# A change to a kernel

A Trainium2 kernel in raw Bass. Each change is traced through the code before it is run; then its result is given, and at the end why.

## The inputs

From the reference program:

~~~python
kernel_name = 'mk_xattn_seq_d2_seqx_r2_98df86'
~~~

The reference program's inputs, by name, type and shape:

~~~text
x: float32 [16, 256, 512]
ctx_1024: float32 [16, 256, 512]
mask_BxSxS2_bk0: bool [16, 256, 256]
L0_xattn_qn_w: float32 [512]
L0_xattn_qn_b: float32 [512]
L0_xattn_cn_w: float32 [512]
L0_xattn_cn_b: float32 [512]
L0_xattn_n2_w: float32 [512]
L0_xattn_n2_b: float32 [512]
L0_xattn_q_w: float32 [512, 512]
L0_xattn_kv_w: float32 [512, 1024]
L0_xattn_proj_w: float32 [512, 512]
L0_xattn_proj_b: float32 [512]
L0_xattn_fc1_w: float32 [512, 2048]
L0_xattn_fc1_b: float32 [2048]
L0_xattn_fc2_w: float32 [2048, 512]
L0_xattn_fc2_b: float32 [512]
L1_xattn_Wq1: float32 [16, 512, 32]
L1_xattn_Wk1: float32 [16, 512, 32]
L1_xattn_Wv1: float32 [16, 512, 32]
L1_xattn_Wq2: float32 [16, 512, 32]
L1_xattn_Wk2: float32 [16, 512, 32]
L1_xattn_Wv2: float32 [16, 512, 32]
L1_xattn_ln1_g: float32 [512]
L1_xattn_ln1_b: float32 [512]
L1_xattn_ln2_g: float32 [512]
L1_xattn_ln2_b: float32 [512]
L1_xattn_ln3_g: float32 [512]
L1_xattn_ln3_b: float32 [512]
L1_xattn_fc1_w: float32 [512, 512]
L1_xattn_fc1_b: float32 [512]
L1_xattn_fc2_w: float32 [512, 512]
L1_xattn_fc2_b: float32 [512]
~~~

## The kernel

This version passes the check below. Parts that the changes do not touch are left out, as marked.

~~~python
import math
from contextlib import ExitStack
import numpy as np
import concourse.bass as bass
from concourse import mybir
F32 = mybir.dt.float32
F32R = mybir.dt.float32r
BF16 = mybir.dt.bfloat16
I32 = mybir.dt.int32
U8 = mybir.dt.uint8
ALU = mybir.AluOpType
ACT = mybir.ActivationFunctionType
AX_X = mybir.AxisListType.X
P = 128
B, S, C = 16, 256, 512
H = 16
DH = C // H
KC = C // P
HC = P // DH
TT = S // P
# ... lines 21 to 26 left out
UNITS = KC * TT * 2
# ... lines 28 to 32 left out
class Chain:
# ... lines 34 to 41 left out
    def done(self, ins):
        ins.then_inc(self.sem, 1)
        self.k += 1
# ... lines 45 to 70 left out
SLOT = 16 * KB
# ... lines 72 to 76 left out
        self.nc, self.kind, self.at, self.end = nc, kind, start, start + size
# ... lines 78 to 86 left out
        self.ident = r("ident", [P, P])
# ... lines 88 to 114 left out
def attention_phase(nc, kind, x_src, ctx_src, mask_src, dst, mats, vecs, common, last):
    masked_ctx, causal, cross = kind == "mask", kind == "causal", kind == "cross"
    lengths = not masked_ctx
    two = not causal
    NP = 4 if two else 2
    NM = len(mats)
    by_quads = causal
    LOADS = IT * QUADS
    normed_at = [nc.dram_tensor(f"mask_normed_{n}", [B, S, C], F32).ap() for n in ("rows", "context")
                 ] if masked_ctx else []
    masked_at = nc.dram_tensor("cross_masked_context", [B, S, C], F32).ap() if cross else None
    def spread(i):
        return causal or i < 3
    def squares(b):
        return (causal and not (isinstance(b, int) and b == 0)
                or masked_ctx and not (isinstance(b, int) and b == 0)
# ... lines 131 to 133 left out
    ident, keep = common.ident, common.keep
    key, own_head, ones = common.key, common.own_head, common.ones
    rest = room(REST, 75 * KB)
    SLOTS = {"mask": (0, 1, 2, 3), "causal": (2, 0, 4), "cross": (5, 6, 7, 0, 2)}[kind]
    W = [room(SLOT * i, SLOT)(f"w{m}", [P, 2, KC, C], F32R) for m, i in enumerate(SLOTS)]
    if masked_ctx:
        x_in = rest("x_in", [P, TT, C])
        c_in = rest("c_in", [P, TT, C])
# ... lines 142 to 150 left out
        V = r("v", [P, TT, H, DH])
        z32 = r("z32", [P, KC, S])
        probT = room(5 * SLOT, SLOT)("probT", [P, 8, 512])
        r = room(6 * SLOT, SLOT)
        zT = [r(f"zT_{part}", [P, KC, S], F32R) for part in ("hi", "lo")]
        res = r("res", [P, TT, C])
        p_bias = r("p_bias", [P, C])
        r = room(7 * SLOT, SLOT)
        stage = r("stage", [P, KC, C])
        mask = r("mask", [P, TT, S])
        m_in = r("m_in", [P, TT, S], U8)
        OT = r("ot", [P, 2 * S])
        rs32 = r("rs32", [P, TT, 2 * HC, DH])
        wcol = r("wcol", [P, 4, KC])
        sums = r("sums", [P, KC // 2, TT, 2 * HC])
        low = r("low", [P, 4, TT])
        rs = r("rs", [P, TT, 2 * HC])
# ... lines 168 to 172 left out
        raw = [probT[:, 0:4, :], probT[:, 4:8, :], prob[:].rearrange("p u t s -> p u (t s)"), stage[:]]
    else:
        xT = [rest(f"xT_{part}", [P, KC, S], F32R) for part in ("hi", "lo")]
        probT = rest("probT", [P, 8, 512])
        prob = rest("prob", [P, 4, TT, S])
        x_in = rest("x_in", [P, TT, C])
        z = rest("z", [P, TT, C])
        res = rest("res", [P, TT, C])
# ... lines 181 to 190 stand in the diff
            x_quads = [r("x_by_quads0", [P, QUADS, P])]
# ... lines 192 to 198 stand in the diff
        big = r("big", [P, TT])
        m_next = r("m_next", [P, TT])
        m_cur = r("m_cur", [P, TT])
        n_norms = 2 if cross else 1
        minus_mean = [r(f"minus_mean{i}", [P, TT]) for i in range(n_norms)]
# ... lines 204 to 206 left out
    if causal:
        cT = xT
        g_rep = r("g_rep", [P, C])
        b_rep = r("b_rep", [P, C])
        tri = r("tri", [P, 3 * P])
        t32.append(r("t32_1", [P, 2, S]))
        raw = [room(REST + at * KB, 8 * KB)(f"raw{i}", [P, KC, C])[:] for i, at in enumerate((44, 52, 36))]
    if cross:
# ... lines 215 to 217 left out
        x_quads.append(r("x_by_quads1", [P, QUADS, P]))
# ... lines 219 to 222 left out
        g_rep = r("g_rep", [P, C])
        b_rep = r("b_rep", [P, C])
        f2b = r("f2b", [P, C])
        g3 = r("g3", [P, C])
        r = room(REST + 44 * KB, 31 * KB)
        stage = r("stage", [P, KC, C])
        raw = [stage[:]] + [r(f"raw{i}", [P, KC, C])[:] for i in (1, 2)]
        raw += raw[0:2]
        c_in = r("c_in", [P, TT, C])
        b3 = r("b3", [P, C])
# ... lines 233 to 238 left out
    where = dict(zip(
        {"mask": ("SC0", "SC1", "SC2", "SC3", "PT", "O", "W0", "W1"),
         "causal": ("SC0", "SC1", "W1", "O", "SC2", "SC3", "W0", "PT"),
         "cross": ("SC0", "SC1", "W0", "O", "SC2", "SC3", "W1", "PT")}[kind],
        banks(nc, kind, {
            "mask": ("scores0", "scores1", "scores2", "scores3", "probsT", "attended", "work0", "work1"),
            "causal": ("scores0", "scores1", "work1", "attended", "scores2", "scores3", "work0", "probsT"),
            "cross": ("scores0", "scores1", "work0", "attended", "scores2", "scores3", "work1", "probsT")}[kind])))
    SC = [where[f"SC{i}"] for i in range(HC)]
    PT, O, W0, W1 = where["PT"], where["O"], where["W0"], where["W1"]
    HALF = C // 2
    T_BANK = (W1, O) if causal else (SC[2], SC[3], SC[2], SC[3])
# ... lines 251 to 254 left out
    def turned_rows(b, k):
        if squares(b):
            return t32[k // 2][:, k % 2] if masked_ctx else t32[k][:]
        return t_bank(b, k)[:].rearrange("p (c t) -> p c t", c=2)
    def project_bank(b, t):
        return SC[2 + t] if isinstance(b, int) and b == B else W1
    QK_BANK = W1 if cross else W0
    V_BANK = W0 if cross else W1
# ... lines 263 to 269 stand in the diff
        if masked_ctx:
            return [(wcol[q * QUAD:(q + 1) * QUAD, i, :],
                     v.rearrange("(i k) q -> i k q", i=QUAD)[:, :, q:q + 1].rearrange("i k o -> i (k o)"))
                    for i, v in enumerate(vecs[0:4]) for q in range(QUADS)]
        out = [(g_rep[:], vecs[0].partition_broadcast(P)), (b_rep[:], vecs[1].partition_broadcast(P))]
        if cross:
# ... lines 276 to 279 left out
    WIDTH = (P, S) if causal else (S, S)
    FROM = (0, P) if causal else (0, S)
    def sync(sp):
        def load_rows(b, first=False):
            if not first:
                if masked_ctx and (not isinstance(b, int) or b > 1):
# ... lines 286 to 298 left out
        def rows_by_quads(b):
            if not isinstance(b, int) or b > 2:
                hold(sp, s["t_ps"], NP * (b - 1) + 2, s)
            for t in range(TT):
                at = x_src[bass.ds(b, 1), t * P:(t + 1) * P]
                for q in range(QUADS):
                    sp.dma_start(x_quads[t][q * QUAD:(q + 1) * QUAD],
                                 at[:, :, q * P:(q + 1) * P].rearrange("o (a j) c -> j (o a) c", j=QUAD)
# ... lines 307 to 337 left out
        def store(b):
            hold(sp, s["out_ready"], b + 1, s)
            sp.dma_start(tokens(dst, b), (res if masked_ctx else y)[:]).then_inc(stored, IT)
# ... lines 341 to 344 left out
        def load_vecs():
            for to, frm in where_vecs():
                sp.dma_start(to, frm, allow_slow_non_contiguous=masked_ctx).then_inc(s["vec_loaded"], IT)
# ... lines 348 to 449 left out
    def gpsimd(pool):
        def constants():
# ... lines 452 to 456 left out
            pool.affine_select(out=by_head, in_=by_head, compare_op=ALU.is_ge, fill=0.0, base=0,
                               pattern=[[-DH, HC], [0, DH]], channel_multiplier=1).then_inc(s["head_chain"], 1)
            pool.wait_ge(s["head_chain"], 2)
            pool.affine_select(out=by_head, in_=by_head, compare_op=ALU.is_ge, fill=0.0, base=DH - 1,
                               pattern=[[DH, HC], [0, DH]], channel_multiplier=-1).then_inc(s["head_chain"], 1)
# ... lines 462 to 464 left out
        if masked_ctx:
            pool.memset(ident[:], 0.0).then_inc(s["pool_chain"], 1)
# ... lines 467 to 487 left out
        def gain(b, k):
            hold(pool, s["t_ps"], NP * b + k + 1, s)
            at = 2 * (k // 2)
# ... lines 491 to 501 left out
        def add_bias(b):
            pool.wait_ge(s["res_loaded"], IT * b)
            for t in range(TT):
                pool.tensor_tensor(res[:, t], res[:, t], p_bias[:], ALU.add).then_inc(s["res_biased"], 1)
# ... lines 506 to 527 left out
        def residual(b, res=res):
            hold(pool, s["post_ps"], 2 * b, s)
            for t in range(TT):
                pool.tensor_tensor(res[:, t], res[:, t], g_rep[:], ALU.mult).then_inc(s["res_gained"], 1)
# ... lines 532 to 547 left out
        def last_gain(b):
            gain, shift = (g3, b3) if cross else (g_rep, b_rep)
            for t in range(TT):
                pool.tensor_tensor(y[:, t], y[:, t], gain[:], ALU.mult).then_inc(s["gained"], 1)
# ... lines 552 to 622 left out
        if masked_ctx:
# ... lines 624 to 627 left out
            pool.tensor_tensor(first_bias[:], minus_mean[:, 0:TT], rstd[:, 0:TT], ALU.mult).then_inc(s["first_rstd"], 1)
# ... lines 629 to 631 left out
            for t in range(TT):
                pool.tensor_scalar(c_in[:, t], c_in[:, t], minus_mean[:, TT + t:TT + t + 1],
                                   rstd[:, TT + t:TT + t + 1], ALU.add, ALU.mult).then_inc(s["x_ready"], 2)
# ... lines 635 to 653 left out
        if masked_ctx:
# ... lines 655 to 658 left out
        if lengths:
# ... lines 660 to 666 left out
    def scalar(act):
        def matrix_hi(i, quarters=range(KC)):
            act.wait_ge(s[f"stage_loaded{i}"], IT)
            for k in quarters:
                act.activation(W[i][:, 0, k], raw[i][:, k], ACT.Copy, scale=-SCALE if i == 0 else 1.0
                               ).then_inc(s["w_hi_done"], 1)
        def turned(b, k):
            act.wait_ge(s["t_ps"], NP * b + k + 1)
            if masked_ctx:
                at = 2 * (k // 2)
                for i in range(2):
                    ch = 2 * (k % 2) + i
                    ins = act.activation(t32[k // 2][:, k % 2, i, :], turned_rows(b, k)[:, i], ACT.Identity,
                                         scale=wcol[:, at, ch:ch + 1], bias=wcol[:, at + 1, ch:ch + 1])
                ins.then_inc(s["t_act"], 1)
                return
            if causal and k == 1 and (not isinstance(b, int) or b > 0):
                act.wait_ge(s["v_ps"], 2 * b)
            to = (xT if k < 2 else cT)[0][:, 2 * (k % 2):2 * (k % 2) + 2, :]
            act.activation(to, turned_rows(b, k), ACT.Copy).then_inc(s["t_hi"], 1)
        def qk(b, c):
# ... lines 688 to 694 left out
            act.activation(QK[:, c % 2, 1:3, :], G[:].rearrange("p (a s) -> p a s", a=2), ACT.Copy
                           ).then_inc(s["qk_hi"], 1)
        def values(b, h):
            act.wait_ge(s["v_ps"], 2 * b + h + 1)
            if not isinstance(b, int) or b > 0:
                act.wait_ge(s["av_done"], KC * b - (0 if h else 2))
            act.activation(V[:, :, h * H // 2:(h + 1) * H // 2, :],
                           V_BANK[:].rearrange("p (t h d) -> p t h d", t=TT, d=DH), ACT.Copy
                           ).then_inc(s["v_ready"], 1)
        def exps(b, u):
            act.wait_ge(s["masked"], UNITS * b + u + 1)
            c, h = u // HC, u % HC
            for qt in range(TT):
# ... lines 708 to 715 stand in the diff
            act.wait_ge(s["pt_ready"], UNITS * b + u + 1)
            if u % HC == 0 and (c >= 2 or not isinstance(b, int) or b > 0):
                act.wait_ge(s["av_done"], KC * b + c - 1)
            n = sum(WIDTH)
            act.activation(probT[:, u % 8, 0:n], PT_BANK[u % HC][:, 0:n], ACT.Copy).then_inc(s["copied"], 1)
# ... lines 721 to 735 stand in the diff
                for i in range(2):
                    ch = 2 * p + i
                    ins = act.activation(x2T[0][:, ch, :], POST_BANK[p][:, i * S:(i + 1) * S], ACT.Identity,
                                         scale=gb_col[:, 0, ch:ch + 1])
            else:
                act.wait_ge(s["z_done"], KC * (b - 1) + 2 * p + 3)
                if p == 0 and (not isinstance(b, int) or b > 1):
                    act.wait_ge(s["proj_ps"], TT * (b - 1))
                ins = act.activation(zT[0][:, 2 * p:2 * p + 2, :], z32[:, 2 * p:2 * p + 2, :], ACT.Copy)
            ins.then_inc(s["post_hi"], 1)
        def last_relu(b):
            for m in range(KC):
                act.wait_ge(s["f1_ps"], 2 * (b - 1) + m + 1)
                act.activation(h32[:, m, :], END_BANK[m][:, 0:S], ACT.Relu, bias=f1c[:, m:m + 1]
                               ).then_inc(s["f1_act"], 1)
        def relu(b, p):
            act.wait_ge(s["f1_ps"], 2 * (b - 1) + p + 1)
            act.wait_ge(s["bias_done"], 1)
            for i in range(2):
                m = 2 * p + i
                ins = act.activation(h32[:, m, :], (W0 if p else W1)[:, i * S:(i + 1) * S], ACT.Relu,
                                     bias=f1c[:, m:m + 1])
# ... lines 758 to 923 left out
        def cross_turn(b, prev, cur, nxt):
# ... lines 925 to 931 left out
            if cur:
# ... lines 933 to 941 left out
                if not prev:
                    act.wait_ge(last["z_done"], KC * B + 1)
# ... lines 944 to 1013 left out
        if masked_ctx:
            act.wait_ge(s["first_rstd"], 2)
            for t in range(TT):
                act.activation(x_in[:, t], x_in[:, t], ACT.Identity, scale=rstd[:, t:t + 1],
                               bias=first_bias[:, t:t + 1]).then_inc(s["first_ready"], 1)
# ... lines 1019 to 1076 left out
    def vector(dve):
        head = {"mask": 6, "causal": 13, "cross": 14}[kind]
        per = {"mask": 4, "causal": 17, "cross": 23}[kind]
        chain = Chain(dve, s["chain"], head, per)
# ... lines 1081 to 1121 left out
        def front(b):
            dve.wait_ge(s["x_loaded"], IT * (b + 1))
            if masked_ctx and isinstance(b, int) and b == 0:
                for i, sem in enumerate((s["first_var"], s["var_ready"])):
                    if i:
                        dve.wait_ge(s["c_loaded"], IT)
                    both = slice(TT * i, TT * (i + 1))
# ... lines 1129 to 1136 left out
                    dve.tensor_scalar(minus_mean[:, both], mv[:, both, 0], -1.0, None, ALU.mult)
                    dve.tensor_scalar(rstd[:, both], mv[:, both, 1], EPS, None, ALU.add).then_inc(sem, 1)
            elif masked_ctx:
# ... lines 1140 to 1142 left out
                chain.done(ins)
# ... lines 1144 to 1146 left out
                chain.done(ins)
                chain.wait()
                dve.tensor_scalar(minus_mean[:], mv[:, :, 0], -1.0, None, ALU.mult)
                dve.tensor_scalar(rstd[:], mv[:, :, 1], EPS, None, ALU.add).then_inc(s["var_ready"], 1)
            else:
                chain.done(dve.tensor_reduce(big[:], x_in[:], AX_X, ALU.max, apply_absolute_value=True))
        def rows_seen(b):
            chain.wait()
            largest = common.largest[:, bass.ds(b * TT, TT)] if causal else big[:]
            dve.tensor_scalar(m_next[:], largest, 0.0, None, ALU.not_equal).then_inc(s["x_seen"], 1)
        def turned(b, k):
            dst_t = (xT if k < 2 else cT)
            sl = slice(2 * (k % 2), 2 * (k % 2) + 2)
            if masked_ctx:
# ... lines 1161 to 1172 left out
            G = QK_BANK
            dve.wait_ge(s["qk_hi"], KC * b + c + 1)
            dve.tensor_tensor(QK[:, r, 0:4:3, :], G[:].rearrange("p (a s) -> p a s", a=2),
                              QK[:, r, 1:3, :].bitcast(F32), ALU.subtract).then_inc(s["qk_lo"], 1)
        def cuts(b, c):
# ... lines 1178 to 1185 stand in the diff
            chain.done(dve.reciprocal(nan0[:, one], lens[:, one]))
            chain.wait()
            dve.tensor_scalar(nan0[:, one], nan0[:, one], 0.0, None, ALU.mult).then_inc(s["nan_done"], 1)
        def mask_floats(b):
            dve.wait_ge(s["m_loaded"], IT * (b + 1))
            if not isinstance(b, int) or b > 0:
                dve.wait_ge(s["masked"], UNITS * b)
            dve.tensor_scalar(mask[:], m_in[:], F32_MAX, None, ALU.mult).then_inc(s["m_ready"], 1)
        def minima(b, c, heads=range(HC)):
            for h in heads:
                masks_and_minima(b, HC * c + h)
        def masks_and_minima(b, u):
            c, h = u // HC, u % HC
            if masked_ctx and u == 0:
# ... lines 1200 to 1206 left out
            else:
                for qt in range(TT):
                    at = slice(FROM[qt], FROM[qt] + WIDTH[qt])
                    extra = tri[:, at] if causal else mask[:, qt, :]
                    ins = dve.tensor_tensor_reduce(SC[h][:, at], SC[h][:, at], extra, 1.0, F32_MAX, ALU.add,
                                                   ALU.min, low[:, u % 4, qt:qt + 1])
            ins.then_inc(s["masked"], 1)
        def over_sums(b, p):
            dve.wait_ge(s["exp_done"], UNITS * b + 2 * HC * (p + 1))
            chain.done(dve.reciprocal(rs[:], sums[:, p]))
            chain.wait()
            dve.tensor_copy(rs32[:], rs[:].unsqueeze(3).to_broadcast([P, TT, 2 * HC, DH])).then_inc(s["rs_done"], 1)
        def normed(b, p):
            dve.wait_ge(s["z_ps"], 2 * b + p + 1)
# ... lines 1221 to 1236 stand in the diff
            chain.done(ins)
            chain.wait()
            dve.tensor_scalar(minus_mean[i][:], mv[:, :, 0], -1.0, None, ALU.mult)
            dve.tensor_scalar(rstd[i][:], mv[:, :, 1], EPS, None, ALU.add).then_inc(s["lnvar"], 1)
        def normed_rows(b, res=res):
            dve.wait_ge(s["lnrstd"], 2 * (b - 1) + 1)
            for t in range(TT):
                ins = dve.tensor_scalar(res[:, t], res[:, t], minus_mean[0][:, t:t + 1], rstd[0][:, t:t + 1],
                                        ALU.add, ALU.mult)
            ins.then_inc(s["res_done"], 1)
        def shift_through():
            dve.wait_ge(s["bias_ps"], 2)
            dve.tensor_tensor(f1c[:, 0:2], W1[:, 0:2], f1b[:, 0:2], ALU.add)
            dve.tensor_tensor(f1c[:, 2:4], W0[:, 2:4], f1b[:, 2:4], ALU.add).then_inc(s["bias_done"], 1)
        def add_z(b):
            dve.wait_ge(s["res_loaded"], IT * b)
            dve.wait_ge(s["z_done"], KC * b + 1)
            for t in range(TT):
                ins = dve.tensor_tensor(res[:, t], res[:, t], z[:, t], ALU.add)
            chain.done(ins)
        def row_stats():
# ... lines 1258 to 1260 left out
            chain.done(ins)
            chain.hold(s)
        def post_lo(b, p):
            dve.wait_ge(s["post_hi"], 2 * (b - 1) + p + 1)
            if cross:
                for i in range(2):
                    ch = 2 * p + i
                    ins = dve.scalar_tensor_tensor(out=x2T[1][:, ch, :], in0=POST_BANK[p][:, i * S:(i + 1) * S],
                                                   scalar=gb_col[:, 0, ch:ch + 1],
                                                   in1=x2T[0][:, ch, :].bitcast(F32), op0=ALU.mult,
# ... lines 1271 to 1275 left out
        def project(b, t):
# ... lines 1277 to 1279 left out
            dve.tensor_tensor(res[:, t], project_bank(b, t)[:], res[:, t], ALU.add).then_inc(s["proj_read"], 1)
# ... lines 1281 to 1283 left out
        def hidden_parts(b, p):
            sl = slice(2 * p, 2 * p + 2)
# ... lines 1286 to 1290 left out
        def fed(b, t):
# ... lines 1292 to 1295 left out
            dve.tensor_tensor(y[:, t], W0[:], f2b[:], ALU.add).then_inc(s["proj_read"], 1)
            dve.wait_ge(s["proj_read"], TT * (b - 1) + t + 2)
            chain.done(dve.scalar_tensor_tensor(out=y[:, t], in0=y[:, t], scalar=m0[:, t:t + 1],
                                                in1=res[:, t], op0=ALU.mult, op1=ALU.add))
            chain.wait()
            chain.done(dve.bn_stats(stats[:, t, :], y[:, t]))
# ... lines 1302 to 1304 left out
        def rows_kept(b):
            chain.done(dve.tensor_copy(m_cur[:], m_next[:]))
# ... lines 1307 to 1309 left out
        def mask_turn(b, prev, cur, nxt, after=True):
# ... lines 1311 to 1376 left out
                dve.sem_inc(s["chain"], 2)
# ... lines 1378 to 1460 left out
        def cross_turn(b, prev, cur, nxt, after):
# ... lines 1462 to 1491 left out
            if cur:
                attended(b, 0)
# ... lines 1494 to 1506 left out
            if prev:
                chain.done(dve.tensor_copy(m0[:], keep[:, bass.ds((b - 1) * TT, TT)]))
# ... lines 1509 to 1520 left out
            if cur:
                attended(b, 1)
# ... lines 1523 to 1536 left out
            if cur:
                attended(b, 2)
# ... lines 1539 to 1544 left out
                fed(b, 1)
            else:
                matrix_lo(4, (2, 3))
            if nxt:
                qk_lo(b + 1, 1)
            if prev and nxt:
# ... lines 1551 to 1559 stand in the diff
            dve.wait_ge(s["z_done"], KC * (B - 1) + c1 + 1)
            for t in range(TT):
                ins = dve.tensor_tensor(x_in[:, t, c0 * P:c1 * P], x_in[:, t, c0 * P:c1 * P], z[:, t, c0 * P:c1 * P],
                                        ALU.add)
            chain.done(ins)
            chain.wait()
            for t in range(TT):
                for c in range(c0, c1):
                    ins = dve.bn_stats(last_stats[:, t, c, :], x_in[:, t, c * P:(c + 1) * P])
            chain.done(ins)
            chain.wait()
# ... lines 1571 to 1578 stand in the diff
            chain.done(ins)
            chain.wait()
            chain.done(dve.tensor_scalar(minus_mean[0][:], mv[:, :, 0], -1.0, None, ALU.mult))
            dve.tensor_scalar(rstd[0][:], mv[:, :, 1], EPS, None, ALU.add).then_inc(s["end_var"], 1)
            chain.wait()
            dve.wait_ge(s["end_var"], 1)
            ln_var(b - 1, 1)
            dve.wait_ge(s["end_rstd"], 1)
            for t in range(TT):
                ins = dve.tensor_scalar(x_in[:, t], x_in[:, t], minus_mean[0][:, t:t + 1], rstd[0][:, t:t + 1],
                                        ALU.add, ALU.mult)
# ... lines 1590 to 1600 left out
            for t in range(TT):
                ins = dve.scalar_tensor_tensor(out=x_in[:, t], in0=f2b[:], scalar=m0[:, t:t + 1], in1=x_in[:, t],
                                               op0=ALU.mult, op1=ALU.add)
            chain.done(ins)
            chain.wait()
            for t in range(TT):
                dve.wait_ge(s["proj_ps"], TT * (b - 1) + t + 1)
                chain.done(dve.scalar_tensor_tensor(out=c_in[:, t], in0=SC[t][:], scalar=m0[:, t:t + 1],
                                                    in1=x_in[:, t], op0=ALU.mult, op1=ALU.add))
                chain.wait()
                chain.done(dve.bn_stats(stats[:, t, :], c_in[:, t]))
                chain.wait()
                chain.done(dve.bn_aggr(mv[:, t, :], stats[:, t, :]))
                chain.wait()
                dve.tensor_scalar(rstd[1][:, t:t + 1], mv[:, t, 1:2], EPS, None, ALU.add).then_inc(s["tail_var"], 1)
                chain.done(dve.scalar_tensor_tensor(out=c_in[:, t], in0=c_in[:, t], scalar=mv[:, t, 0:1],
                                                    in1=g3[:], op0=ALU.subtract, op1=ALU.mult))
            chain.wait()
            for t in range(TT):
                dve.wait_ge(s["tail_rstd"], t + 1)
                dve.scalar_tensor_tensor(out=c_in[:, t], in0=c_in[:, t], scalar=rstd[1][:, t:t + 1], in1=b3[:],
                                         op0=ALU.mult, op1=ALU.add).then_inc(s["tail_ready"], 1)
        def turn(b, prev=True, cur=True, nxt=True, after=True):
# ... lines 1624 to 1629 left out
            else:
                yield from mask_turn(b, prev, cur, nxt, after) if masked_ctx else causal_turn(b, prev, cur, nxt)
        dve.sem_inc(s["z_done"], 1)
        dve.sem_inc(s["proj_read"], 1)
        if masked_ctx:
# ... lines 1635 to 1716 left out
    def tensor(pe):
        def turn_over(b, k):
# ... lines 1719 to 1728 left out
            for i in range(2):
                ch = 2 * (k % 2) + i
                for t in range(TT):
                    tile = (src[:, t].rearrange("p (f k) -> p k f", k=KC)[:, ch] if spread(0)
                            else src[:, t, ch * P:(ch + 1) * P])
                    ins = pe.transpose(t_bank(b, k)[:, i * S + t * P:i * S + (t + 1) * P], tile, ident[:])
# ... lines 1735 to 1750 left out
        def energies0(b, c):
# ... lines 1752 to 1757 left out
            if c == 1 and isinstance(b, int) and b == 0:
                pe.wait_ge(s["len_ready"], 1)
            for n, (a, p) in enumerate(PASSES):
                ins = pe.matmul(PT[:, 0:S], Q0[:, a, :], QK[:, c % 2, 2 + p, :], start=(n == 0), stop=(n == 2))
            ins.then_inc(s["e0_ps"], 1)
        def scores(b, c):
# ... lines 1764 to 1766 left out
            if lengths:
                pe.wait_ge(s["cut_ready"], n)
            if c > 0 or not isinstance(b, int) or b > 0:
                pe.wait_ge(s["exp_done"], UNITS * b + HC * c)
                pe.wait_ge(s["copied"], UNITS * b + HC * c - 2)
            for qt in range(TT):
                at = slice(FROM[qt], FROM[qt] + WIDTH[qt])
                for m, (a, p) in enumerate(PASSES):
                    for h in range(HC):
                        own = slice(h * DH, (h + 1) * DH)
                        ins = pe.matmul(SC[h][:, at], QK[own, r, 1 - a, qt * P:(qt + 1) * P],
                                        QK[own, r, 2 + p, 0:WIDTH[qt]], start=(m == 0),
                                        stop=(masked_ctx and m == 2))
                if lengths:
                    for h in range(HC):
                        own = slice(h * DH, (h + 1) * DH)
                        ins = pe.matmul(SC[h][:, at], ones[own, :], cut[own, r, 0:WIDTH[qt]],
                                        start=False, stop=True)
            ins.then_inc(s["s_ready"], 1)
        def turn_probs(b, u):
            n = UNITS * b + u + 1
            h = u % HC
            pe.wait_ge(s["exp_done"], n)
            if h == 3:
                pe.wait_ge(s["copied"], n - 1)
            at = 0
            for kt in range(TT):
                for qt in range(TT):
                    if kt * P < WIDTH[qt]:
                        ins = pe.transpose(PT_BANK[h][:, at:at + P], prob[:, u % 4, qt, kt * P:(kt + 1) * P],
                                           ident[:])
                        at += P
            ins.then_inc(s["pt_ready"], 1)
# ... lines 1800 to 1829 stand in the diff
            for i in range(2):
                for qt in range(TT):
                    ins = pe.transpose(O[:, i * S + qt * P:i * S + (qt + 1) * P],
                                       rs32[:, qt, HC * i:HC * (i + 1)].rearrange("p h d -> p (h d)"), ident[:])
            ins.then_inc(s["z_ps"], 1)
        def post_turn(b, p, res=res):
            src = res
            for i in range(2):
                for t in range(TT):
                    ch = 2 * p + i
                    ins = pe.transpose(POST_BANK[p][:, i * S + t * P:i * S + (t + 1) * P],
                                       src[:, t, ch * P:(ch + 1) * P], ident[:])
# ... lines 1842 to 1862 left out
        def cross_end(b):
            turn_probs(b, -1)
            attend(b, -1)
            attended(b, -1)
# ... lines 1867 to 1903 left out
                    pe.wait_ge(s["t_lo"], t_lo + k // 2 + 1)
                for n, (a, c) in enumerate(PASSES):
                    ins = pe.matmul(out, lhs(k, a), rhs(k, c), start=(k == 0 and n == 0),
                                    stop=(k == KC - 1 and n == len(PASSES) - 1))
            return ins
# ... lines 1909 to 1916 stand in the diff
            turn_sums(b, -1)
            project(b, 1, 0)
            pe.wait_ge(s["post_lo"], 2 * b)
            project(b, 0, 1)
            project(b, 1, 1)
# ... lines 1922 to 1929 stand in the diff
            turn_probs(b, 0)
            turn_probs(b, 1)
            if prev:
                turn_sums(b, -1)
            turned_free(b, 0)
            turn_probs(b, 2)
            pe.wait_ge(s["v_ready"], 2 * b + 1)
# ... lines 1937 to 1950 left out
            if prev:
                pe.wait_ge(s["post_lo"], 2 * b)
                pe.wait_ge(s["v_ready"], 2 * b + 2)
                project(b, 0, 0)
                project(b, 0, 1)
            turn_probs(b, 7)
# ... lines 1957 to 1964 stand in the diff
            turn_probs(b, 8)
            turn_probs(b, 9)
            turn_sums(b, 0)
            turned_free(b, 2)
            turn_probs(b, 10)
# ... lines 1970 to 1995 left out
            if nxt:
                if prev:
                    pe.wait_ge(s["proj_read"], TT * b + 1)
                else:
                    pe.wait_ge(s["v_ready"], 2 * b + 2)
# ... lines 2001 to 2005 left out
        def causal_turn(b, prev, cur, nxt):
# ... lines 2007 to 2012 left out
            if prev:
                attend(b, -1)
            if not cur:
                yield ROOM
                yield ROOM
                attended(b, -1)
# ... lines 2019 to 2025 left out
            if prev:
                attended(b, -1)
            keys(b, 2, 1)
            pe.wait_ge(s["len_ready"], KC * b + 2)
            turn_probs(b, 2)
            pe.wait_ge(s["v_ready"], 2 * b + 1)
# ... lines 2032 to 2049 left out
            pe.wait_ge(s["len_ready"], KC * b + 3)
# ... lines 2051 to 2077 left out
            pe.wait_ge(s["len_ready"], KC * b + 4)
# ... lines 2079 to 2099 left out
            if nxt:
                keys(b + 1, 1, 1)
                pe.wait_ge(s["len_ready"], KC * (b + 1) + 1)
# ... lines 2103 to 2107 left out
        def cross_turn(b, prev, cur, nxt):
# ... lines 2109 to 2127 left out
            if cur:
                values(b, 0, 1)
                pe.wait_ge(s["len_ready"], KC * b + 2)
# ... lines 2131 to 2136 left out
            if cur:
                if not prev:
                    pe.wait_ge(last["z_done"], KC * B + 1)
# ... lines 2140 to 2152 left out
            if cur:
                pe.wait_ge(s["v_ready"], 2 * b + 1)
                values(b, 1, 0)
                pe.wait_ge(s["len_ready"], KC * b + 3)
# ... lines 2157 to 2162 left out
            if prev:
# ... lines 2164 to 2169 left out
                pe.wait_ge(s["z_done"], KC * b + 2 if cur else KC * B + 1)
# ... lines 2171 to 2192 left out
            if prev:
                if cur:
                    pe.wait_ge(s["v_ready"], 2 * b + 2)
# ... lines 2196 to 2198 left out
            else:
                pe.wait_ge(s["v_ready"], 2 * b + 2)
                shift_through(1)
            if cur:
                attended(b, 1)
                pe.wait_ge(s["len_ready"], KC * b + 4)
# ... lines 2205 to 2240 left out
            if nxt:
                keys(b + 1, 1)
                pe.wait_ge(s["len_ready"], KC * (b + 1) + 1)
# ... lines 2244 to 2293 left out
        if cross:
            pe.wait_ge(last["v_ready"], 2 * B)
# ... lines 2296 to 2317 left out
            pe.wait_ge(last["copied"], UNITS * (B - 1) + 12)
# ... lines 2319 to 2322 left out
            pe.wait_ge(s["len_ready"], 1)
            yield OPENING
            pe.wait_ge(last["exp_done"], UNITS * B)
            pe.wait_ge(last["copied"], UNITS * B - 2)
# ... lines 2327 to 2333 left out
            pe.wait_ge(last["copied"], UNITS * B)
# ... lines 2335 to 2353 left out
def mlp_phase(nc, x_src, dst, normed, w1, w2, n_w, n_b, b1, b2, common, last):
# ... lines 2355 to 2376 left out
    ident = common.ident
    F1, TB, ACC = [], [], []
    for n, bank in enumerate(banks(nc, "mlp", ("acc2", "acc3", "turned0", "turned1", "acc0", "acc1", "f1_0", "f1_1"))):
# ... lines 2380 to 2441 left out
    def gpsimd(pool):
# ... lines 2443 to 2445 left out
        def residual(b, first=False):
# ... lines 2447 to 2449 left out
            for t in range(NT):
                pool.tensor_tensor(y[:, t], x[:, t], b2r[:], ALU.add).then_inc(s["x_biased"], 1)
# ... lines 2452 to 2465 left out
    def scalar(act):
        def matrix_hi(i, quarters=range(4)):
            act.wait_ge(s[f"stage_loaded{i % 2}"], IT * (i // 2 + 1))
            for k in quarters:
                act.activation(part_of(0, i)[:, k, :], stage[:, i % 2, k, :], ACT.Copy).then_inc(s["w_hi"], 1)
        def turned(b, k):
# ... lines 2472 to 2474 left out
            act.activation(xT32[:, k % 2, :], TB[k % 2][:], ACT.Identity, scale=ncol[:, 0, k:k + 1],
                           bias=ncol[:, 1, k:k + 1]).then_inc(s["t_act"], 1)
        def gelu(b, m):
            act.wait_ge(s["f1_ps"], MH * b + m + 1)
            act.activation(h32[:, m % 2, :], F1[m % 2][:], ACT.Gelu, bias=b1col[:, m:m + 1]).then_inc(s["gelu"], 1)
# ... lines 2480 to 2529 left out
    def vector(dve):
        dve.sem_inc(s["acc_read"], 1)
        def norm(b):
# ... lines 2533 to 2541 left out
            dve.tensor_scalar(rstd[:], mv[:, :, 1], EPS, None, ALU.add).then_inc(s["var_ready"], 1)
# ... lines 2543 to 2643 left out
    def tensor(pe):
# ... lines 2645 to 2663 left out
        def down(b, m, first=False):
# ... lines 2665 to 2667 left out
            for t in range(NT):
                if first and m == 0:
                    if t == 0:
                        pe.wait_ge(last["copied"], HC * KC * B)
                    elif t == 1:
                        pe.wait_ge(last["z_done"], KC * B + 1)
# ... lines 2674 to 2789 left out
~~~

## The check

Each version is built for the chip and then run in the instruction-level simulator with its race detector on. The run must end, and the outputs must be finite and agree with the reference within bounds. A version can fail by a data race, a semaphore race, a deadlock, NaN or inf, wrong values, a read of memory that it has not written, or a refusal by the build. The simulator fills memory that was never written with NaN and refuses most reads of bytes that still belong to an earlier tile.

## Change 1, to the kernel above

~~~diff
--- before.py
+++ after.py
@@ -181,10 +181,10 @@
         r = room(3 * SLOT, SLOT)
         QK = r("qk_parts", [P, 2, 4, S], F32R)
         V = r("v", [P, TT, H, DH])
-        OT = r("ot", [P, S])
-        sums = r("sums", [P, KC, TT, HC])
+        OT = [r("ot0", [P, S])]
+        sums = r("sums", [P, KC // 2, TT, 2 * HC])
         low = r("low", [P, 4, TT])
-        rs = r("rs", [P, TT, HC])
+        rs = r("rs", [P, TT, 2 * HC])
         if causal:
             t32 = [r("t32_0", [P, 2, S])]
         if cross:
@@ -192,7 +192,7 @@
         r = room(SLOT, SLOT)
         y = r("y", [P, TT, C])
         Q0 = r("q0", [P, 2, P], F32R)
-        flags = r("flags", [P, S])
+        OT.append(r("ot1", [P, S]))
         cut = r("cut", [P, 2, S], F32R)
         lens = r("lens", [P, KC])
         nan0 = r("nan0", [P, KC])
@@ -263,7 +263,6 @@
     POST_BANK = (W1, O) if cross else (SC[2], O)
     PT_BANK = (SC[0], SC[1], PT, PT)
     END_BANK = (W0, PT, SC[2], SC[3])
-    Oz = O[:, S:2 * S].rearrange("p (t h d) -> p t h d", t=TT, h=HC)
     s = Signals(nc, kind)
     stored = common.s[f"{kind}_stored"]
     def where_vecs():
@@ -708,8 +707,7 @@
                 w = WIDTH[qt]
                 ins = act.activation(prob[:, u % 4, qt, 0:w], SC[h][:, FROM[qt]:FROM[qt] + w], ACT.Exp,
                                      bias=low[:, u % 4, qt:qt + 1], scale=-1.0,
-                                     accum_out=(sums[:, c // 2, qt, HC * (c % 2) + h:HC * (c % 2) + h + 1]
-                                                if masked_ctx else sums[:, c, qt, h:h + 1]))
+                                     accum_out=sums[:, c // 2, qt, HC * (c % 2) + h:HC * (c % 2) + h + 1])
             ins.then_inc(s["exp_done"], 1)
         def copy(b, u):
             c = u // HC
@@ -721,15 +719,13 @@
         def pair_kept(b, p):
             act.wait_ge(s["av_done"], KC * b + 2 * p + 2)
             act.activation(OT[:], O[:], ACT.Copy).then_inc(s["ot_done"], 1)
-        def attended(b, c):
-            n = KC * b + c + 1
-            act.wait_ge(s["av_done"], n)
-            if lengths:
-                act.wait_ge(s["nan_done"], n)
-                ins = act.activation(OT[:], O[:, 0:S], ACT.Identity, bias=nan0[:, c % KC:c % KC + 1])
-            else:
-                ins = act.activation(OT[:], O[:, 0:S], ACT.Copy)
-            ins.then_inc(s["ot_done"], 1)
+        def attended(b, c, n=1):
+            act.wait_ge(s["av_done"], KC * b + c + n)
+            act.wait_ge(s["nan_done"], KC * b + c + n)
+            for i in range(n):
+                at = S * ((c + i) % 2)
+                act.activation(OT[(c + i) % 2][:], O[:, at:at + S], ACT.Identity,
+                               bias=nan0[:, (c + i) % KC:(c + i) % KC + 1]).then_inc(s["ot_done"], 1)
         def post_hi(b, p):
             if cross:
                 act.wait_ge(s["post_ps"], 2 * (b - 1) + p + 1)
@@ -1178,8 +1174,8 @@
             n = KC * b + c + 1
             one = slice(c, c + 1)
             dve.wait_ge(s["e0_ps"], n)
-            dve.tensor_scalar(flags[:], PT[:, 0:S], 0.0, None, ALU.not_equal, ALU.add, accum_out=lens[:, one]
-                              ).then_inc(s["len_ready"], 1)
+            dve.tensor_scalar(cut[:, c % 2, :], PT[:, 0:S], 0.0, None, ALU.not_equal, ALU.add,
+                              accum_out=lens[:, one]).then_inc(s["len_ready"], 1)
             dve.wait_ge(s["len_ready"], n)
             dve.tensor_scalar(cut[:, c % 2, :], key[:], lens[:, one], CUT / DH, ALU.is_ge, ALU.mult
                               ).then_inc(s["cut_ready"], 1)
@@ -1221,16 +1217,18 @@
             at = 2 * (p % 2)
             dve.tensor_tensor(z32[:, at:at + 2, :], OT[:].rearrange("p (c s) -> p c s", c=2),
                               O[:].rearrange("p (c s) -> p c s", c=2), ALU.mult).then_inc(s["z_done"], 2)
-        def attended(b, c):
-            dve.wait_ge(s["z_ps"], KC * b + c + 1)
+        def attended(b, c, n=1):
+            dve.wait_ge(s["z_ps"], KC * b + c + n)
             c = c % KC
-            chain.done(dve.reciprocal(rs[:], sums[:, c]))
+            some, at = slice(HC * (c % 2), HC * (c % 2 + n)), S * (c % 2)
+            own = rs[:, :, some]
+            chain.done(dve.reciprocal(own, sums[:, c // 2, :, some]))
             chain.wait()
-            chain.done(dve.tensor_tensor(rs[:], rs[:], m_cur[:].unsqueeze(2).to_broadcast([P, TT, HC]), ALU.mult))
+            chain.done(dve.tensor_tensor(own, own, m_cur[:].unsqueeze(2).to_broadcast([P, TT, HC * n]), ALU.mult))
             chain.wait()
-            dve.tensor_tensor(z[:, :, c * P:(c + 1) * P].rearrange("p t (h d) -> p t h d", h=HC),
-                              Oz, rs[:].unsqueeze(3).to_broadcast([P, TT, HC, DH]), ALU.mult
-                              ).then_inc(s["z_done"], 1)
+            dve.tensor_tensor(z[:, :, c * P:(c + n) * P].rearrange("p t (h d) -> p t h d", h=HC * n),
+                              O[:, at:at + n * S].rearrange("p (t h d) -> p t h d", t=TT, h=HC * n),
+                              own.unsqueeze(3).to_broadcast([P, TT, HC * n, DH]), ALU.mult).then_inc(s["z_done"], n)
         def ln_var(b, i):
             for t in range(TT):
                 ins = dve.bn_aggr(mv[:, t, :], stats[:, t, :])
@@ -1551,9 +1549,10 @@
                 ln_var(b, 1)
         def last_sums():
             dve.wait_ge(s["exp_done"], UNITS * B)
-            chain.done(dve.reciprocal(rs[:], sums[:, KC - 1]))
+            own = rs[:, :, HC:]
+            chain.done(dve.reciprocal(own, sums[:, 1, :, HC:]))
             chain.wait()
-            chain.done(dve.tensor_tensor(rs[:], rs[:], m_cur[:].unsqueeze(2).to_broadcast([P, TT, HC]), ALU.mult))
+            chain.done(dve.tensor_tensor(own, own, m_cur[:].unsqueeze(2).to_broadcast([P, TT, HC]), ALU.mult))
             chain.wait()
         def last_rows(c0, c1):
             dve.wait_ge(s["last_loaded"], IT)
@@ -1571,8 +1570,10 @@
         def cross_end(b):
             chain.done(dve.tensor_copy(m0[:], keep[:, (B - 1) * TT:B * TT]))
             dve.wait_ge(s["z_ps"], KC * B)
-            dve.tensor_tensor(z[:, :, C - P:C].rearrange("p t (h d) -> p t h d", h=HC), Oz,
-                              rs[:].unsqueeze(3).to_broadcast([P, TT, HC, DH]), ALU.mult).then_inc(s["z_done"], 1)
+            dve.tensor_tensor(z[:, :, C - P:C].rearrange("p t (h d) -> p t h d", h=HC),
+                              O[:, S:].rearrange("p (t h d) -> p t h d", t=TT, h=HC),
+                              rs[:, :, HC:].unsqueeze(3).to_broadcast([P, TT, HC, DH]), ALU.mult
+                              ).then_inc(s["z_done"], 1)
             last_rows(KC - 1, KC)
             for t in range(TT):
                 ins = dve.bn_aggr(mv[:, t, :], last_stats[:, t].rearrange("p k s -> p (k s)"))
@@ -1800,30 +1801,27 @@
         def turned_free(b, c):
             if c > 0 or not isinstance(b, int) or b > 0:
                 pe.wait_ge(s["copied"], UNITS * b + HC * c)
-        def attend(b, c):
-            pe.wait_ge(s["copied"], UNITS * b + HC * (c + 1))
-            if c % 2 == 0:
-                pe.wait_ge(s["v_ready"], 2 * b + 1 + c // 2)
-            at = 0
-            if masked_ctx:
+        def attend(b, c, n=1):
+            pe.wait_ge(s["z_done"], KC * b + c + 1)
+            for c in range(c, c + n):
+                pe.wait_ge(s["copied"], UNITS * b + HC * (c + 1))
                 if c % 2 == 0:
-                    pe.wait_ge(s["z_done"], KC * b + c + 1)
-                else:
-                    at = S
-            else:
-                pe.wait_ge(s["z_done"], KC * b + c + 1)
-            for kt in range(TT):
-                q0 = P if causal and kt else 0
-                for h in range(HC):
-                    ins = pe.matmul(O[h * DH:(h + 1) * DH, at + q0:at + S], V[:, kt, HC * (c % KC) + h, :],
-                                    probT[:, (HC * c + h) % 8, kt * S:kt * S + S - q0],
-                                    start=(kt == 0), stop=(kt == 1))
-            ins.then_inc(s["av_done"], 1)
-        def attended(b, c):
-            pe.wait_ge(s["ot_done"], KC * b + c + 1)
-            for qt in range(TT):
-                ins = pe.transpose(O[:, S + qt * P:S + (qt + 1) * P], OT[:, qt * P:(qt + 1) * P], ident[:])
-            ins.then_inc(s["z_ps"], 1)
+                    pe.wait_ge(s["v_ready"], 2 * b + 1 + c // 2)
+                at = S * (c % 2)
+                for kt in range(TT):
+                    q0 = P if causal and kt else 0
+                    for h in range(HC):
+                        ins = pe.matmul(O[h * DH:(h + 1) * DH, at + q0:at + S], V[:, kt, HC * (c % KC) + h, :],
+                                        probT[:, (HC * c + h) % 8, kt * S:kt * S + S - q0],
+                                        start=(kt == 0), stop=(kt == 1))
+                ins.then_inc(s["av_done"], 1)
+        def attended(b, c, n=1):
+            pe.wait_ge(s["ot_done"], KC * b + c + n)
+            for i in range(n):
+                for qt in range(TT):
+                    at = S * (c % 2) + (n * qt + i) * P
+                    ins = pe.transpose(O[:, at:at + P], OT[(c + i) % 2][:, qt * P:(qt + 1) * P], ident[:])
+            ins.then_inc(s["z_ps"], n)
         def turn_sums(b, p):
             pe.wait_ge(s["rs_done"], 2 * b + p + 1)
             pe.wait_ge(s["ot_done"], 2 * b + p + 1)
@@ -1909,8 +1907,7 @@
         def scores_taken(b, u):
             pe.wait_ge(s["exp_done"], UNITS * b + u + 1)
         def mask_end(b):
-            attend(b, -2)
-            attend(b, -1)
+            attend(b, -2, 2)
             yield ROOM
             pe.wait_ge(s["post_lo"], 2 * b - 1)
             project(b, 0, 0)
@@ -1922,8 +1919,7 @@
         def mask_turn(b, prev, cur, nxt):
             if prev:
                 scores(b, 0)
-                attend(b, -2)
-                attend(b, -1)
+                attend(b, -2, 2)
                 pe.wait_ge(s["qk_lo"], KC * b + 1)
                 queries(b, 1)
                 keys(b, 1)
@@ -1957,8 +1953,7 @@
             if not nxt:
                 yield ROOM
             scores(b, 2)
-            attend(b, 0)
-            attend(b, 1)
+            attend(b, 0, 2)
             pe.wait_ge(s["qk_lo"], KC * b + 3)
             queries(b, 3).then_inc(s["x_left"], 1)
             keys(b, 3)
~~~

### Trace

1. The hunks in order:
 - (181) `OT` becomes a list holding `ot0` [P,S]; `sums` is [P,2,TT,8] and `rs` is [P,TT,8], both in slot 3, causal and cross only.
 - (192) `flags` [P,S] in slot 1 is replaced by `ot1` [P,S].
 - (263) `Oz` is dropped.
 - (708) The `accum_out` index takes one form for all kinds.
 - (721) Scalar `attended` reads half `c%2` of bank O into `OT[c%2]`, signalling `ot_done`.
 - (1178) The `not_equal` scratch output moves from `flags` to `cut[:, c % 2, :]`.
 - (1221) Vector `attended` uses halves of `rs`, `sums` and O.
 - (1551, 1571) `last_sums` and `cross_end` use the upper halves.
 - (1800) Tensor `attend` and `attended` take `n` and use half `c%2`.
 - (1909, 1922, 1957) The masked phase calls `attend(.., 2)`.

2. Space. Slot 3 holds QK 8192, V 4096, ot0 1024, sums 128, low 32, rs 64 bytes, then `t32_0` at 2048 bytes for causal. That totals 15584 of 16384. For cross, `x_by_quads0` is [P,QUADS,P], also 2048 bytes with QUADS = 4. In slot 1, `ot1` takes exactly the 1024 bytes of `flags`, so `cut` keeps its offset. `OT.append` sits at the indentation of the same else branch that built the list. The masked phase keeps its own [P,2*S] `OT` and never indexes it as a list in the printed functions. Space closes.

3. `sums`. For c = 0..3 the old block was `sums[:, c, qt, h]`; the new one is `sums[:, c//2, qt, 4*(c%2)+h]`. Units u = 0, 6 and 15 map to (0, 0), (0, 6) and (1, 7). The reader, `sums[:, c // 2, :, some]` with `some` = 0:4 or 4:8, matches. Could the vector read of 0:4 collide with a scalar write of 4:8? The elements are distinct. Strided concurrent halves already occur in `V`: `values(b, 0)` may write heads 0..7 once `av_done` reaches KC*b - 2, while the tensor engine still reads heads 8..15. An interval-only detector would already reject that.

4. Bank O, causal or cross, b = 0. `z_done` starts at 1 through `dve.sem_inc(s["z_done"], 1)`. `attend(0,0)` waits for 1, writes O[:,0:256], and raises `av_done` to 1. Scalar waits for `av_done` 1 and `nan_done` 1, copies to `OT[0]`, and raises `ot_done` to 1. Tensor `attended(0,0)` waits for that and transposes into O[:,0:256], the half just copied out. Vector waits for `z_ps` 1, reads O[:,0:256], and raises `z_done` to 2. `attend(0,1)` waits for `z_done` 2 and uses O[:,256:512]. Chunk 3 and the call with c = -1 both use half 1. Does overwriting the source half race? `wait_ge(s["ot_done"], KC * b + c + 1)` orders the scalar read before it. Does a bank collision appear between halves? The next `attend` waits for the vector read, so only one engine is in the bank in this cycle.

5. Accumulation bits. The PSUM page of the Trainium skill says a `first_mm` matmul clears the bits of the whole bank on the quadrants written. With DH = 32, head h owns quadrant h. The kt = 0 loop starts each quadrant once, then kt = 1 adds to columns kt = 0 set; for causal, `at+128:at+256` lies inside that range. The other half may lose its bits, but its value is complete, and data is not cleared. For masked pairs, chunk 1's start clears chunk 0's bits after chunk 0's kt = 1 matmul was issued; the same page says tensor writes land in issue order. This closes too.

6. Masked pairs. Old `attend(b,0)` waited for `copied`, `v_ready` and `z_done`; `attend(b,1)` waited for `copied` only. The new form waits for `z_done` first, then `copied` and `v_ready` for c = 0, then `copied` for c = 1, with `av_done` raised once per chunk. The same thresholds in another order on one queue remove nothing. For c = -2, c%2 = 0 and `v_ready` is 2*b + 1 - 1 = 2b, as before.

7. WAR on `OT`. Scalar writes `OT[c%2]` for c = 2 after `av_done` 3, whose matmuls waited for `z_done` 3, behind `z_ps` 2, behind the transposes that read `OT[0]`. Ordered. Every OT read follows a full write of [P,S], so no unwritten bytes are read.

8. `cut` as scratch. Does the first write overtake the tensor read of `cut[:, c%2]` by `scores(b, c-2)`? The second write, unchanged, stood under the same `dve.wait_ge(s["e0_ps"], n)`, with only the engine's own `len_ready` between, so it already needed that read finished. The two vector writes are separated by `dve.wait_ge(s["len_ready"], n)`, and the tensor engine reads only after `cut_ready`. Is an F32R output with `accum_out` legal? The second instruction already writes F32R there, the 0 and 1 values are exact, and the accumulator target `lens` is still F32. Nothing printed shows the accumulation check looking at the main output; the Trainium skill does not say.

9. `rs`. Even chunks use 0:4, odd 4:8, with `chain.wait()` between the steps. `last_sums` prepares chunk 3 in `rs[:, :, HC:]` from `sums[:, 1, :, HC:]`; `cross_end` multiplies it with `O[:, S:]`, where `attend(B,-1)` and `attended(B,-1)` put chunk 3. Shapes agree: [P,2,4,32] on each side. One PSUM input and one SBUF input keep the vector product legal.

10. Phase boundaries. `ot1` lives longer than `flags`: chunk 3's transpose reads it late. Causal and cross place `ot1` identically in slot 1, and cross writes `ot1` only after its own first odd `av_done`, behind causal's transposes on the tensor queue. The placement of the MLP phase's tiles and its loads over slot 1 are in lines left out, so that boundary cannot be decided here. Uses of O by `T_BANK` in causal and by `POST_BANK` in cross span the full bank, which already required both halves to be free.

11. Weighing. No printed line gives a race, a mismatched count or a wrong half. The riskiest new access is the transpose back into the half of O that scalar has just read, closed by the `ot_done` wait; after it comes `ot1`'s longer life. The forecast is that the version passes.

Verdict before the run: it passes the check (chance of passing: 77 in 100).

### Result

The version passed the check.

## Why change 1 passed

A near version failed with a data race:

~~~text
PsumBankConflict: PSUM bank conflict (core 0): PE WRITE(causal_attended) and the earlier DVE READ(causal_attended) both use PSUM bank 3, partitions 0-31, and nothing orders them: the earlier instruction is DVE instruction #2168 and engine PE is only synchronized with DVE instructions through #2163.
Prior Instruction I-6627 : DVE TensorTensor wait:S[causal_chain]>=7 out=[dt.float32@causal_z_126_set:[[1024, 128], [512, 2], [1, 128]]] in=[dt.float32@causal_attended_set:[[512, 128], [1, 256]], dt.float32@causal_rs_133_set:[[16, 128], [8, 2], [1, 4], [0, 32]]] op=AluOpType.mult  update:S[causal_z_done]++1
[cut]
~~~

From that version to this one (the hunks that bear on the fault; 4 others are left out):

~~~diff
--- before.py
+++ after.py
@@ -1802,17 +1802,18 @@
             if c > 0 or not isinstance(b, int) or b > 0:
                 pe.wait_ge(s["copied"], UNITS * b + HC * c)
-        def attend(b, c):
-            pe.wait_ge(s["copied"], UNITS * b + HC * (c + 1))
-            if c % 2 == 0:
-                pe.wait_ge(s["v_ready"], 2 * b + 1 + c // 2)
-            pe.wait_ge(s["z_done"], KC * b + c - c % 2 + 1)
-            at = S * (c % 2)
-            for kt in range(TT):
-                q0 = P if causal and kt else 0
-                for h in range(HC):
-                    ins = pe.matmul(O[h * DH:(h + 1) * DH, at + q0:at + S], V[:, kt, HC * (c % KC) + h, :],
-                                    probT[:, (HC * c + h) % 8, kt * S:kt * S + S - q0],
-                                    start=(kt == 0), stop=(kt == 1))
-            ins.then_inc(s["av_done"], 1)
+        def attend(b, c, n=1):
+            pe.wait_ge(s["z_done"], KC * b + c + 1)
+            for c in range(c, c + n):
+                pe.wait_ge(s["copied"], UNITS * b + HC * (c + 1))
+                if c % 2 == 0:
+                    pe.wait_ge(s["v_ready"], 2 * b + 1 + c // 2)
+                at = S * (c % 2)
+                for kt in range(TT):
+                    q0 = P if causal and kt else 0
+                    for h in range(HC):
+                        ins = pe.matmul(O[h * DH:(h + 1) * DH, at + q0:at + S], V[:, kt, HC * (c % KC) + h, :],
+                                        probT[:, (HC * c + h) % 8, kt * S:kt * S + S - q0],
+                                        start=(kt == 0), stop=(kt == 1))
+                ins.then_inc(s["av_done"], 1)
         def attended(b, c, n=1):
             pe.wait_ge(s["ot_done"], KC * b + c + n)
~~~

The easiest place to break is bank O in the causal and cross phases. Two chunks now occupy its two 256-column halves, so it can look as if an odd chunk need not wait for its even partner.

The line that keeps it right is `pe.wait_ge(s["z_done"], KC * b + c + 1)` in `attend`, called there with n=1. For b = 0, c = 1 it waits for 2, and the vector engine raises `z_done` to 2 only with the multiply that reads chunk 0's half of O.

The near version waited for `KC * b + c - c % 2 + 1`, which is 1 for the same chunk. The odd chunk's matmuls could then write one half while the vector multiply still read the other. The message shows this: a DVE multiply reading `causal_attended` and updating `causal_z_done`, with PE synchronized only through #2163 and not #2168. The PE instruction is not printed; partitions 0-31 make it likely head 0's matmul in `attend`.

The rule comes from the message and the PSUM page: two engines conflict by bank and quadrant, even at disjoint columns. The old kernel had the full wait outside the masked phase.

Masked pairs wait once because one copy, `pair_kept`, takes both halves after both matmul groups. The pass does not settle behaviour on a chip.

The trace in hindsight. Step 4 decided it: "The next `attend` waits for the vector read" is the ordering that the near version lacked. The recounts hold: 15584 bytes in slot 3 with `t32_0`, `z_done` 1 then 2, and `v_ready` 2b for c = -2.

Step 11 ranks the transpose behind `ot_done` as riskiest, while the near failure was at the `z_done` wait that step 4 had already closed. Step 8 left the build's view of an F32R scratch output with `accum_out` open; the build accepted it. Step 10 rested on left-out lines for the MLP boundary and for the uses of O through `T_BANK` and `POST_BANK`; the checker reported no fault there. Step 2's QUADS = 4 is also not printed.

To carry over. When a change splits one PSUM bank into halves for alternate chunks, check that the next matmul still waits for the other engine's read of the other half, since disjoint columns of one bank and quadrant still conflict.
